# A change to a kernel

A Trainium2 kernel in raw Bass. Each change is traced through the code before it is run; then its result is given, and at the end why.

## The inputs

From the reference program:

~~~python
kernel_name = 'mk_cond_seq_d4_seqx_r4_5c7849'
~~~

The reference program's inputs, by name, type and shape:

~~~text
x: float32 [16, 256, 256]
cond_1024: float32 [16, 256]
mask_BxSxSx11_ik0: int32 [16, 256, 256, 11]
L0_cond_Wm: float32 [256, 1536]
L0_cond_bm: float32 [1536]
L0_cond_Lam_re: float32 [64]
L0_cond_Lam_im: float32 [64]
L0_cond_B_re: float32 [64, 256]
L0_cond_B_im: float32 [64, 256]
L0_cond_C_re: float32 [256, 64]
L0_cond_C_im: float32 [256, 64]
L0_cond_D_diag: float32 [256]
L0_cond_log_step: float32 [64]
L0_cond_Wc: float32 [256, 512]
L0_cond_bc: float32 [512]
L0_cond_W1: float32 [256, 1024]
L0_cond_b1: float32 [1024]
L0_cond_W2: float32 [1024, 256]
L0_cond_b2: float32 [256]
L1_cond_W_self: float32 [256, 512]
L1_cond_b_self: float32 [256]
L1_cond_w_bias: float32 [11]
L1_cond_b_bias: float32 []
L1_cond_Wq: float32 [2, 256, 256]
L1_cond_bq: float32 [2, 256]
L1_cond_Wk: float32 [2, 256, 256]
L1_cond_bk: float32 [2, 256]
L1_cond_Wout: float32 [2, 16, 16, 256]
L1_cond_bout: float32 [2, 256]
L2_cond_ada_w: float32 [256, 1536]
L2_cond_ada_b: float32 [1536]
L2_cond_ssm_w1: float32 [256, 256]
L2_cond_ssm_b1: float32 [256]
L2_cond_ssm_w2: float32 [256, 256]
L2_cond_ssm_b2: float32 [256]
L2_cond_ff_w1: float32 [256, 512]
L2_cond_ff_b1: float32 [512]
L2_cond_ff_w2: float32 [512, 256]
L2_cond_ff_b2: float32 [256]
L3_cond_norm1_w: float32 [256]
L3_cond_film1_w: float32 [256, 512]
L3_cond_film1_b: float32 [512]
L3_cond_q_w: float32 [256, 256]
L3_cond_q_b: float32 [256]
L3_cond_k_w: float32 [256, 256]
L3_cond_k_b: float32 [256]
L3_cond_v_w: float32 [256, 256]
L3_cond_v_b: float32 [256]
L3_cond_proj_w: float32 [256, 256]
L3_cond_proj_b: float32 [256]
L3_cond_norm2_w: float32 [256]
L3_cond_film2_w: float32 [256, 512]
L3_cond_film2_b: float32 [512]
L3_cond_mlp_w1: float32 [256, 1024]
L3_cond_mlp_b1: float32 [1024]
L3_cond_mlp_w2: float32 [1024, 256]
L3_cond_mlp_b2: float32 [256]
~~~

## The kernel

This version passes the check below. Parts that the changes do not touch are left out, as marked.

~~~python
from contextlib import ExitStack
import numpy as np
import concourse.bass as bass
from concourse import mybir
ALU = mybir.AluOpType
ACT = mybir.ActivationFunctionType
AX = mybir.AxisListType
F32 = mybir.dt.float32
BF16 = mybir.dt.bfloat16
I32 = mybir.dt.int32
P = 128
B = 16
NTOK = 256
T = NTOK // P
D = 256
K = D // P
STATES = 64
HEADS, DH, NONGT, LABELS = 16, 16, 20, 11
HPC = 4
CH = HEADS // HPC
HPK = P // DH
# ... lines 22 to 32 left out
NMOD = K * len(MOD)
NMOD0, NMOD2, NMOD3 = K * len(MOD0), K * len(MOD2), K * len(MOD3)
# ... lines 35 to 44 left out
BIASED = ["ff0", "ssm", "ff2"]
GATES = ["s5", "ff0", "ssm", "ff2"]
MLPS = {
    "ff0": (1024, ACT.Gelu_apprx_tanh, "layer", 1e-5),
    "ssm": (256, ACT.Gelu, "layer", 1e-6),
    "ff2": (512, ACT.Gelu_apprx_tanh, "layer", 1e-6),
    "ff3": (1024, ACT.Gelu, "rms", 1e-6),
}
# ... lines 53 to 59 stand in the diff
        def sb(name, shape, dt=F32):
            return ctx.enter_context(nc.sbuf_tensor(name, shape, dt))
        def sem(name):
            return ctx.enter_context(nc.semaphore(name))
        PS = [ctx.enter_context(nc.psum_tensor(f"bank{i}", [P, 512], F32)) for i in range(8)]
        X = sb("X", [P, B * T, D])
# ... lines 66 to 70 left out
        mod = sb("mod", [P, NMOD, B])
# ... lines 72 to 74 left out
        ident = sb("ident", [P, P])
        ident_b = sb("ident_b", [P, P], BF16)
# ... lines 77 to 79 left out
        wmod23 = arena[:, K * NMOD0 * P:].rearrange("p (k n) -> p k n", k=K)
        s5_inT = sb("s5_inT", [P, 2, K, P])
        s5_out = sb("s5_out", [P, 2, D])
        s5_diag = sb("s5_diag", [P, K, P])
# ... lines 84 to 89 left out
        W1 = {n: sb(f"{n}_w1", [P, K, MLPS[n][0]]) for n in MLPS}
        W2 = {n: sb(f"{n}_w2", [P, MLPS[n][0] // P, D]) for n in MLPS}
# ... lines 92 to 104 left out
        hT = sb("hT", [P, 2, K, NTOK])
# ... lines 106 to 110 left out
        s5_in = exT[:, 0, :, :]
# ... lines 112 to 115 left out
        gate_rows = W2["ff3"][0:B, :, :].rearrange("b (g a) d -> b g a d", a=2)
# ... lines 117 to 119 left out
        zc = gT[:, :, 4, :]
        zs = gT[:, :, 5, :]
# ... lines 122 to 145 left out
        nz = sb("nz", [P, 2, T], BF16)
# ... lines 147 to 161 left out
        L = {n: sem(f"loaded_{n}") for n in ("small", "x0", "x", "wmod0", "s5", "wmod23", "w_gat", "w_att")}
        LW = {n: sem(f"loaded_{n}") for n in MLPS}
        consts_done = sem("consts_done")
# ... lines 165 to 170 left out
        s5_in_ready = sem("s5_in_ready")
        s5_inT_psum = sem("s5_inT_psum")
        s5_ready = sem("s5_ready")
        mod23_psum = sem("mod23_psum")
        gates0_ready = sem("gates0_ready")
        gates2_ready = sem("gates2_ready")
# ... lines 177 to 179 left out
        S = {}
# ... lines 181 to 198 left out
        s5 = {k: sem(f"s5_{k}") for k in
                                ("bu_psum", "bu_ready", "rot_ready", "scan_ready", "zs_ready", "zc_ready")}
        ga = {k: sem(f"gat_{k}") for k in
                                ("adj_used", "adj_w", "lab", "cnt", "pen", "cb", "xs_ready", "nz_ready", "nz_psum",
                                 "sf_psum", "sfA_ready", "sfT_ready", "kvrep_ready", "q_psum", "q_ready", "k_psum",
                                 "KB_ready", "v_psum", "VB_ready", "s_psum", "s_biased", "smax_done", "s_shifted",
                                 "exp_done", "ssum_done", "srec_done", "w_ready", "wT_psum", "wT_ready", "bias_done")}
# ... lines 206 to 213 left out
        def wait_x(eng, n, b):
            if n == "s5":
                if isinstance(b, int) and b < 2:
                    eng.wait_ge(L["x0"], 16)
                else:
                    eng.wait_ge(L["x"], 16 * (B // 2 - 1))
# ... lines 220 to 235 left out
        def after(b, lag):
            return not isinstance(b, int) or b >= lag
        def before_end(b, ahead):
            return not isinstance(b, int) or b + ahead < B
        @block.sync
        def _(sp):
            def load(dst, src, s):
                sp.dma_start(dst, src).then_inc(s, 16)
            load(cols[:, :], A["cols"], L["small"])
            load(cond[:, :, :], A["cond"], L["small"])
            load(rows[:, :], A["rows"].partition_broadcast(P), L["small"])
# ... lines 247 to 262 stand in the diff
            def load_gate(n, g):
                def one(b, par):
# ... lines 265 to 267 left out
                    sp.dma_start(gates[:, par, :, :].rearrange("p a d -> p (a d)"),
                                 src.broadcast_to([P, 2 * D])).then_inc(gate_loaded[par], 16)
                steps(sp, one)
            sp.wait_ge(gates0_ready, 1)
            sp.dma_start(gate_dram[:, 0:4 * D], gate_rows[:, 0:2, :, :].rearrange("b g a d -> b (g a d)"))\
# ... lines 273 to 275 left out
            sp.wait_ge(gates2_ready, 1)
# ... lines 277 to 292 left out
            sp.wait_ge(S["ff0"]["x_ready"], B)
# ... lines 294 to 297 left out
            def store(b, par):
                sp.wait_ge(S["ff3"]["x_ready"], b + 1)
                if isinstance(b, int):
                    sp.dma_start(ov[:, 2 * b:2 * b + 2, :], X[:, 2 * b:2 * b + 2, :]).then_inc(stored, 16)
                else:
                    sp.dma_start(ov[:, bass.ds(b * 2, 2), :], X[:, bass.ds(b * 2, 2), :]).then_inc(stored, 16)
# ... lines 304 to 306 left out
        def _(pool):
            pool.memset(ident[:, :], 0.0).then_inc(const_step, 1)
            pool.memset(ident_b[:, :], 0.0).then_inc(const_step, 1)
# ... lines 310 to 321 left out
            pool.affine_select(out=head_mask[:, :, :], in_=head_mask[:, :, :], compare_op=ALU.is_ge, fill=0.0,
                               base=DH - 1, pattern=[[DH, HPK], [0, NONGT]], channel_multiplier=-1)\
                .then_inc(consts_done, 1)
            pool.affine_select(out=v_mask[:, :, :], in_=v_mask[:, :, :], compare_op=ALU.is_ge, fill=0.0,
                               base=NONGT - 1, pattern=[[NONGT, HPC], [0, DH]], channel_multiplier=-1)\
                .then_inc(consts_done, 1)
# ... lines 328 to 332 left out
            def add_bias(n, b, par):
                pool.wait_ge(S[n]["out_read"], b + 1)
                pool.tensor_tensor(upd[:, par, :, :], upd[:, par, :, :],
                                   gates[:, par, 1:2, :].broadcast_to([P, T, D]), ALU.add).then_inc(S[n]["upd_ready"], 1)
            def s5_step(b, par):
                pool.wait_ge(s5["bu_ready"], 2 * (b + 1))
# ... lines 339 to 341 left out
                if after(b, 2):
                    pool.wait_ge(S["s5"]["out_psum"], b - 1)
                pool.tensor_tensor(zc[:, par, :], zst[:, par, :], cosT[:, :], ALU.mult).then_inc(s5["zc_ready"], 1)
            def begin(n):
                if n in NORMS:
                    inv_std(n, 0, 0)
                    inv_std(n, 1, 1)
# ... lines 349 to 380 left out
        def _(act):
            act.wait_ge(L["small"], 16 * 5)
# ... lines 383 to 389 left out
            def modulate(n, b, par):
                s, j = S[n], NORMED.index(n)
# ... lines 392 to 398 stand in the diff
                        .then_inc(s["hT_ready"], 1)
            def hidden(n, b, par):
                s, (H, fn, _, _) = S[n], MLPS[n]
                banks = H // P // 2
                if after(b, 2):
                    act.wait_ge(s["out_psum"], b - 1)
                for j in range(banks):
                    act.wait_ge(s["hid_psum"], b * banks + (j + 1))
                    bank = PS[2 + hid_bank(banks, par, j)]
                    for i in range(2):
                        m = 2 * j + i
                        act.activation(gT[:, par, m, :], bank[:, i * NTOK:(i + 1) * NTOK], fn,
                                       bias=col(f"{n}_b1", m)).then_inc(s["hid_ready"], 1)
            def gat_copy(b, par):
                wait_x(act, "gat", b)
                if not after(b, 2):
                    act.wait_ge(prev("gat")["xT_psum"], B)
                if after(b, 2):
                    act.wait_ge(S["gat"]["xT_psum"], b - 1)
                    act.wait_ge(ga["nz_ready"], b - 1)
                for t in range(T):
                    act.activation(xn[:, par, t, :], X[:, bass.ds(b * 2 + t, 1), :].rearrange("p o d -> p (o d)"),
                                   ACT.Copy, accum_out=rsum[:, par, t:t + 1]).then_inc(ga["xs_ready"], 1)
            def gat_xT(b, par):
                act.wait_ge(S["gat"]["xT_psum"], b + 1)
                if after(b, 2):
                    act.wait_ge(ga["sf_psum"], b - 1)
                act.activation(hT[:, par, :, :].rearrange("p k n -> p (k n)"), PS[0][:, :], ACT.Copy)\
                    .then_inc(S["gat"]["hT_ready"], 1)
            def gat_self(b, par):
                act.wait_ge(ga["sf_psum"], b + 1)
                if after(b, 1):
                    act.wait_ge(ga["sfT_ready"], K * b)
                for k in range(K):
                    act.activation(sfA[:, k, :], PS[2][:, k * NTOK:(k + 1) * NTOK], ACT.Identity,
                                   bias=col("b_self", k)).then_inc(ga["sfA_ready"], 1)
            def gat_q(b, par):
                if after(b, 2):
                    act.wait_ge(ga["s_psum"], T * (b - 1))
                for d in range(2):
                    act.wait_ge(ga["q_psum"], 2 * b + (d + 1))
                    for k in range(K):
                        act.activation(QT[par][:, d, k, :], PS[3 - d][:, k * NTOK:(k + 1) * NTOK], ACT.Identity,
                                       bias=col("bq", 2 * d + k)).then_inc(ga["q_ready"], 1)
# ... lines 443 to 447 left out
            def gat_wT(b, par, t):
                if after(b, 1) and t == 0:
                    act.wait_ge(S["gat"]["out_psum"], b)
                for d in range(2):
                    act.wait_ge(ga["wT_psum"], 4 * b + (2 * t + d + 1))
                    act.activation(wT[0:HPC * NONGT, t, d, :], PS[7 - 7 * d][0:HPC * NONGT, :], ACT.Copy)\
                        .then_inc(ga["wT_ready"], 1)
            def att_qk(b, par):
                for m, (ready, psum, dst, bank, bias) in enumerate(
                        ((at["q_ready"], at["q_psum"], qT, PS[2], "q_b"), (at["k_ready"], at["k_psum"], kT, PS[3], "k_b"))):
                    act.wait_ge(psum, b + 1)
                    if after(b, 2) and m == 0:
                        act.wait_ge(at["s_psum"], b - 1)
                    for k in range(K):
                        act.activation(dst[:, par, k, :], bank[:, k * NTOK:(k + 1) * NTOK], ACT.Identity,
                                       bias=col(bias, k)).then_inc(ready, 1)
# ... lines 464 to 472 left out
            def begin(n):
                if n == "s5":
                    act.wait_ge(mod0_ready, 1)
                    modulate(n, 0, 0)
                if n == "gat":
                    act.wait_ge(mod23_psum, 2)
                    gat_copy(0, 0)
                    gat_copy(1, 1)
# ... lines 481 to 486 stand in the diff
                    att_qk(0, 0)
                def one(b, par):
                    if n == "s5" and before_end(b, 1):
                        modulate(n, b + 1, 1 - par)
                    if n in MLPS:
# ... lines 492 to 506 stand in the diff
                        att_exp(b, par)
                        if before_end(b, 1):
                            att_qk(b + 1, 1 - par)
                steps(act, one)
                if follow:
                    begin(follow)
            begin("s5")
# ... lines 514 to 516 left out
        def _(pe):
            def group(dst, pairs, inc=None):
                for i, (l, r) in enumerate(pairs):
# ... lines 520 to 525 stand in the diff
                group(PS[2][:, j * B:(j + 1) * B],
                      [(wmod0[:, k, j * P:(j + 1) * P], cond[:, k, :]) for k in range(K)])
            for g, name in enumerate(("gate_a", "gate_ff")):
# ... lines 529 to 548 stand in the diff
                    if n == "att" and after(b, 2):
                        pe.wait_ge(at["exT_ready"], b - 1)
                    if prev(n) is S["gat"] and not after(b, 1):
                        pe.wait_ge(ga["wT_ready"], 4 * B)
                for k in range(K):
                    for t in range(T):
# ... lines 555 to 568 stand in the diff
                elif n != "s5":
                    pe.wait_ge(prev(n)["out_read"], B)
                return PS[6 + par]
            def s5_in_mm(b, par):
                s = S["s5"]
# ... lines 574 to 597 stand in the diff
                pe.wait_ge(s["hT_ready"], K * (b + 1))
                for j in range(banks):
# ... lines 600 to 603 left out
                    for i in range(2):
                        m = 2 * j + i
                        group(PS[2 + hid_bank(banks, par, j)][:, i * NTOK:(i + 1) * NTOK],
                              [(W1[n][:, k, m * P:(m + 1) * P], hT[:, par, k, :]) for k in range(K)],
                              s["hid_psum"] if i else None)
            def down(n, b, par):
                s, H = S[n], MLPS[n][0]
                M = H // P
                bank = out_bank(n, b, par)
# ... lines 613 to 618 left out
            def gat_self(b, par):
                pe.wait_ge(S["gat"]["hT_ready"], b + 1)
                if after(b, 1):
                    pe.wait_ge(ga["q_ready"], 4 * b)
                for m in range(K):
                    group(PS[2][:, m * NTOK:(m + 1) * NTOK],
                          [(w_gat[:, k, m * P:(m + 1) * P], hT[:, par, k, :]) for k in range(K)],
                          ga["sf_psum"] if m == K - 1 else None)
            def gat_q(b, par, d):
                pe.wait_ge(ga["sfT_ready"], K * (b + 1))
                if d == 0 and after(b, 1):
                    pe.wait_ge(ga["VB_ready"], b)
                for m in range(K):
                    a = (1 + d) * D + m * P
                    group(PS[3 - d][:, m * NTOK:(m + 1) * NTOK],
                          [(w_gat[:, k, a:a + P], sfT[par][:, k, :]) for k in range(K)],
                          ga["q_psum"] if m == K - 1 else None)
            def gat_k(b, par):
                for d in range(2):
                    for m in range(K):
                        g = 2 * d + m
                        a = (3 + d) * D + m * P
                        group(PS[1][:, 256 + g * NONGT:256 + (g + 1) * NONGT],
                              [(w_gat[:, k, a:a + P], sfT[par][:, k, 0:NONGT]) for k in range(K)],
                              ga["k_psum"] if g == 3 else None)
            def gat_v(b, par):
                pe.wait_ge(ga["kvrep_ready"], b + 1)
                pe.wait_ge(ga["q_ready"], 4 * b + 2)
                group(PS[3][0:HPC * NONGT, :],
                      [(kvrep[:, k, :, :].rearrange("p h m -> p (h m)"), w_gat[:, k, 5 * D:7 * D]) for k in range(K)],
                      ga["v_psum"])
            def gat_scores(b, par, t):
                if t == 0:
                    pe.wait_ge(ga["KB_ready"], 4 * (b + 1))
# ... lines 653 to 657 left out
                for d in range(2):
                    for k in range(K):
                        mm = pe.matmul(PS[4 + d][:, k * HPK * NONGT:(k + 1) * HPK * NONGT],
# ... lines 661 to 663 left out
                mm.then_inc(ga["s_psum"], 1)
            def gat_wT(b, par, t):
                pe.wait_ge(ga["w_ready"], T * b + (t + 1))
                for d in range(2):
                    bank = PS[7 - 7 * d]
                    if t:
                        pe.wait_ge(ga["wT_ready"], 4 * b + (2 * t + d - 1))
                    elif not d:
                        if after(b, 1):
# ... lines 673 to 678 stand in the diff
                                          prb[t][:, h0:h0 + HPC, :].rearrange("p h m -> p (h m)"), ident[:, :])
                    tr.then_inc(ga["wT_psum"], 1)
            def gat_out(b, par):
                if after(b, 1):
                    pe.wait_ge(S["gat"]["out_read"], b)
                else:
                    pe.wait_ge(prev("gat")["out_read"], B)
                pe.wait_ge(ga["VB_ready"], b + 1)
                for t in range(T):
                    pe.wait_ge(ga["wT_ready"], 4 * b + (2 * t + 2))
                    for k in range(K):
                        pe.matmul(PS[6][:, t * D + k * P:t * D + (k + 1) * P], sfT[par][:, k, t * P:(t + 1) * P],
                                  ident[:, :], start=(k == 0), stop=False, skip_group_check=True)
                    for d in range(2):
                        for c in range(CH):
                            mm = pe.matmul(PS[6][:, t * D + c * HPC * DH:t * D + (c + 1) * HPC * DH],
                                           wT[0:HPC * NONGT, t, d, c * P:(c + 1) * P],
# ... lines 696 to 702 stand in the diff
                        pe.wait_ge(ready, K * b)
                    for m in range(K):
                        a = i * D + m * P
# ... lines 706 to 711 stand in the diff
                    pe.wait_ge(ws_ready, 2)
                for t in range(T):
                    group(PS[5][:, t * D:(t + 1) * D],
                          [(hT[:, par, k, t * P:(t + 1) * P], w_vp[:, k, :]) for k in range(K)],
                          at["v_psum"] if t == T - 1 else None)
# ... lines 717 to 725 left out
            def att_exT(b, par):
                pe.wait_ge(at["exp_done"], T * (b + 1))
                for m in range(T):
                    for t in range(T):
                        tr = pe.transpose(PS[par][:, m * NTOK + t * P:m * NTOK + (t + 1) * P],
                                          ex[:, par, t, m * P:(m + 1) * P], ident[:, :])
                tr.then_inc(at["exT_psum"], 1)
            def att_out(b, par):
                bank = out_bank("att", b, par)
                pe.wait_ge(at["v_ready"], b + 1)
                pe.wait_ge(at["exT_ready"], b + 1)
                for t in range(T):
                    group(bank[:, t * D:(t + 1) * D],
                          [(exT[:, par, m, t * P:(t + 1) * P], vp[:, par, m, :]) for m in range(T)],
# ... lines 740 to 761 stand in the diff
                           for k in range(K)])
                group(PS[5][:, 0:D], [(col("v_b", k).broadcast_to([P, P]), w_att[:, k, 3 * D:4 * D]) for k in range(K)],
                      ws_psum)
            def begin(n):
                transposes(n, 0, 0)
            def phase(n, follow):
                if n == "s5":
                    pe.wait_ge(s5_ready, 1)
                if n in MLPS:
                    pe.wait_ge(LW[n], 32)
# ... lines 772 to 784 stand in the diff
                            s5_in_mm(b, par)
                        else:
# ... lines 787 to 818 stand in the diff
                    begin(follow)
                last = (B - 1) % 2
                if n == "s5":
                    s5_out_mm(B - 1, last)
                elif n in MLPS:
                    down(n, B - 1, last)
                elif n == "gat":
                    gat_out(B - 1, last)
                else:
                    att_out(B - 1, last)
# ... lines 829 to 836 stand in the diff
            def link(ins):
                chain[0] += 1
                ins.then_inc(setup_step, 1)
                dve.wait_ge(setup_step, chain[0])
# ... lines 841 to 848 left out
            def s5_scalars():
                dve.wait_ge(L["small"], 16 * 5)
# ... lines 851 to 861 left out
            def s5_setup():
# ... lines 863 to 879 left out
                dve.wait_ge(L["s5"], 16)
                link(ts(s5_tmp[:, 0, :], s5_bc[:, 0, :], c(20)))
                link(ts(s5_tmp[:, 1, :], s5_bc[:, 0, :], c(23)))
                stt(s5_in[:, 0, :], s5_bc[:, 1, :], c(24), s5_tmp[:, 0, :], ALU.mult, ALU.add).then_inc(s5_in_ready, 1)
                stt(s5_in[:, 1, :], s5_bc[:, 1, :], c(25), s5_tmp[:, 1, :], ALU.mult, ALU.add).then_inc(s5_in_ready, 1)
                link(ts(s5_out[:, 0, :], s5_bc[:, 2, :], c(26)))
                link(ts(s5_out[:, 1, :], s5_bc[:, 3, :], -2.0))
                dve.wait_ge(consts_done, 2)
# ... lines 888 to 907 left out
                dve.wait_ge(s5_inT_psum, 1)
                dve.tensor_copy(s5_inT[:, :, :, :].rearrange("p i k n -> p (i k n)"), PS[4][:, :])\
                   .then_inc(s5_ready, 1)
# ... lines 911 to 931 left out
                link(dve.reciprocal(sig[:, :, :], sig[:, :, :]))
                dve.tensor_tensor(cond_silu[:, :, :], cond[:, :, :], sig[:, :, :], ALU.mult).then_inc(silu_ready, 1)
# ... lines 934 to 944 stand in the diff
                v = lambda name: mod[:, MOD[name]:MOD[name] + K, :]
                for name, sc_, sh in (("ssm", "scale_msa", "shift_msa"), ("ff2", "scale_mlp", "shift_mlp")):
# ... lines 947 to 949 left out
                for name, w, sc_, sh in (("att", "norm1_w", "film1_scale", "film1_shift"),
                                         ("ff3", "norm2_w", "film2_scale", "film2_shift")):
                    j, a = NORMED.index(name), COLS[w][0]
                    link(stt(MS[:, j, :, :], v(sc_), 1.0, cols[:, a:a + K].unsqueeze(2).broadcast_to([P, K, B]),
# ... lines 954 to 959 stand in the diff
            def statistics(n, b, par):
                s, (kind, eps) = S[n], NORMS[n]
                wait_x(dve, n, b)
                for t in range(T):
                    dve.bn_stats(stats[:, par, t, :], X[:, bass.ds(b * 2 + t, 1), :].rearrange("p o d -> p (o d)"))\
# ... lines 965 to 996 left out
            def modulate(n, b, par):
# ... lines 998 to 1004 left out
                for k in range(K):
                    ts(hT[:, par, k, :], PS[par][:, k * NTOK:(k + 1) * NTOK], MS[:, j, k, bass.ds(b, 1)],
                       MH[:, j, k, bass.ds(b, 1)], ALU.mult, ALU.add).then_inc(s["hT_ready"], 1)
            def gate(n, b, par):
                s = S[n]
                dve.wait_ge(s["out_psum"], b + 1)
# ... lines 1011 to 1023 left out
            def s5_rotate(b, par):
# ... lines 1025 to 1027 left out
                for i, table in enumerate((cosT, sinT)):
                    dve.tensor_tensor(bu[:, par, i, :], PS[2 + par][:, i * NTOK:(i + 1) * NTOK], table[:, :],
                                      ALU.mult).then_inc(s5["bu_ready"], 1)
            def s5_scan(b, par):
                dve.wait_ge(s5["rot_ready"], b + 1)
                if after(b, 2):
                    dve.wait_ge(s5["zc_ready"], b - 1)
                    dve.wait_ge(S["s5"]["out_psum"], b - 1)
# ... lines 1036 to 1038 left out
                dve.tensor_tensor(zs[:, par, :], zst[:, par, :], sinT[:, :], ALU.mult).then_inc(s5["zs_ready"], 1)
            def gat_nz(b, par):
                dve.wait_ge(ga["xs_ready"], T * (b + 1))
                if after(b, 2):
                    dve.wait_ge(ga["nz_psum"], b - 1)
                ts(nz[:, par, :], rsum[:, par, :], 0.0, None, ALU.not_equal).then_inc(ga["nz_ready"], 1)
            def gat_labels(b, par):
# ... lines 1046 to 1048 left out
                dve.tensor_reduce(cnt, adj[par], AX.X, ALU.add).then_inc(ga["adj_used"], 1)
                dve.wait_ge(ga["adj_w"], b + 1)
                dve.tensor_reduce(lab, adj_w, AX.X, ALU.add).then_inc(ga["lab"], 1)
# ... lines 1052 to 1057 left out
            def gat_sfT(b, par):
                dve.wait_ge(ga["sfA_ready"], K * (b + 1))
                dve.wait_ge(ga["nz_psum"], b + 1)
                if after(b, 2):
                    dve.wait_ge(S["gat"]["out_psum"], b - 1)
# ... lines 1063 to 1070 left out
            def gat_KB(b, par):
                dve.wait_ge(ga["k_psum"], b + 1)
                if after(b, 2):
                    dve.wait_ge(ga["s_psum"], T * (b - 1))
                for g in range(4):
                    stt(KB[par][:, g, :, :],
                        PS[1][:, 256 + g * NONGT:256 + (g + 1) * NONGT].unsqueeze(1).broadcast_to([P, HPK, NONGT]),
                        col("bk", g), head_mask[:, :, :], ALU.add, ALU.mult).then_inc(ga["KB_ready"], 1)
            def gat_VB(b, par):
                dve.wait_ge(ga["v_psum"], b + 1)
                if after(b, 2):
                    dve.wait_ge(S["gat"]["out_psum"], b - 1)
                M = HPC * NONGT
                dve.tensor_tensor(VB[par].rearrange("p d (c n) -> p (d c) n", c=CH),
                                  PS[3][0:M, :].rearrange("p (g n) -> p g n", n=HPC * DH),
                                  v_mask[:, :, :].rearrange("p h e -> p (h e)").unsqueeze(1)
                                  .broadcast_to([M, 2 * CH, HPC * DH]), ALU.mult).then_inc(ga["VB_ready"], 1)
            def gat_bias(b, par, t):
# ... lines 1089 to 1099 left out
                dve.tensor_reduce(smax[t], sco[t], AX.X, ALU.max).then_inc(ga["smax_done"], 1)
            def gat_sum(b, par, t):
                dve.wait_ge(ga["exp_done"], T * b + (t + 1))
                dve.tensor_reduce(ssum[t], prb[t], AX.X, ALU.add).then_inc(ga["ssum_done"], 1)
                dve.wait_ge(ga["ssum_done"], T * b + (t + 1))
                dve.reciprocal(srec[t], ssum[t]).then_inc(ga["srec_done"], 1)
            def gat_residual(b, par):
                dve.wait_ge(S["gat"]["out_psum"], b + 1)
                o = PS[6][:, :].rearrange("p (t d) -> p t d", t=T)
                dve.tensor_tensor(upd[:, par, :, :], o, bout[:, :].unsqueeze(1).broadcast_to([P, T, D]), ALU.add)\
                   .then_inc(S["gat"]["out_read"], 1)
                dve.wait_ge(S["gat"]["out_read"], b + 1)
                xb = X[:, bass.ds(b * 2, 2), :]
                stt(xb, upd[:, par, :, :], 0.0, xb, ALU.max, ALU.add).then_inc(S["gat"]["x_ready"], 1)
            def att_max(b, par):
                dve.wait_ge(at["s_psum"], b + 1)
                dve.tensor_reduce(amax[:, par, :], PS[4][:, :].rearrange("p (t m) -> p t m", t=T), AX.X, ALU.max)\
                   .then_inc(at["amax_done"], 1)
                dve.wait_ge(at["amax_done"], b + 1)
                if after(b, 2):
                    dve.wait_ge(at["exp_done"], T * (b - 1))
                ts(nmax[:, par, :], amax[:, par, :], -(D ** -0.5)).then_inc(at["nmax_done"], 1)
            def att_v(b, par):
                dve.wait_ge(at["v_psum"], b + 1)
                if after(b, 2):
                    dve.wait_ge(S["att"]["out_psum"], b - 1)
                dve.tensor_copy(vp[:, par, :, :].rearrange("p t d -> p (t d)"), PS[5][:, :]).then_inc(at["v_ready"], 1)
            def att_exT(b, par):
                dve.wait_ge(at["exT_psum"], b + 1)
                if after(b, 2):
                    dve.wait_ge(S["att"]["out_psum"], b - 1)
                dve.tensor_copy(exT[:, par, :, :].rearrange("p m n -> p (m n)"), PS[par][:, :])\
                   .then_inc(at["exT_ready"], 1)
                dve.wait_ge(at["exp_done"], T * (b + 1))
                dve.reciprocal(arec[:, par, :], asum[:, par, :]).then_inc(at["arec_done"], 1)
            def att_residual(b, par):
# ... lines 1136 to 1138 left out
                dve.wait_ge(S["att"]["out_psum"], b + 1)
# ... lines 1140 to 1144 left out
                ins.then_inc(S["att"]["out_read"], 1)
            def begin(n):
                if n in NORMS:
                    for b in range(2):
                        statistics(n, b, b)
                        normalise(n, b, b)
                    if n != "s5":
                        modulate(n, 0, 0)
                if n == "gat":
                    gat_nz(0, 0)
                    gat_nz(1, 1)
            def phase(n, follow):
                if n == "gat":
                    gat_labels(0, 0)
# ... lines 1159 to 1164 stand in the diff
                    more = before_end(b, 1)
                    if n in NORMS and before_end(b, 2):
# ... lines 1167 to 1169 left out
                    if n == "s5":
                        s5_rotate(b, par)
# ... lines 1172 to 1207 stand in the diff
                last = (B - 1) % 2
                if n in ("s5", *MLPS):
# ... lines 1210 to 1212 left out
                elif n == "gat":
                    gat_residual(B - 1, last)
                else:
                    att_residual(B - 1, last)
# ... lines 1217 to 1230 stand in the diff
    def tiles(w):
        return np.ascontiguousarray(w.reshape(-1, P, w.shape[1]).transpose(1, 0, 2))
# ... lines 1233 to 1238 left out
    a["wmod23"] = tiles(np.concatenate([g["L2_cond_ada_w"], g["L3_cond_film1_w"], g["L3_cond_film2_w"]], 1))
# ... lines 1240 to 1288 left out
~~~

## The check

Each version is built for the chip and then run in the instruction-level simulator with its race detector on. The run must end, and the outputs must be finite and agree with the reference within bounds. A version can fail by a data race, a semaphore race, a deadlock, NaN or inf, wrong values, a read of memory that it has not written, or a refusal by the build. The simulator fills memory that was never written with NaN and refuses most reads of bytes that still belong to an earlier tile.

## Change 1, to the kernel above

~~~diff
--- before.py
+++ after.py
@@ -53,7 +53,7 @@
 NORMS = {"s5": ("layer", 1e-5), "att": ("rms", 1e-6), **{n: v[2:] for n, v in MLPS.items()}}
 ORDER = ["s5", "ff0", "gat", "ssm", "ff2", "att", "ff3"]
 NORMED = [n for n in ORDER if n in NORMS]
-FIRST, TURNS = 4, 5
+FIRST, TURNS = 3, 5
 LAST = FIRST + 2 * TURNS
 def build_program(nc, A, out):
     with ExitStack() as ctx:
@@ -247,16 +247,17 @@
             load(ff3_w1[:, 0:4 * D], A["gate_bias"].partition_broadcast(B), L["small"])
             load(ff3_w1[:, 4 * D:7 * D], A["out_bias"].partition_broadcast(B), L["small"])
             load(s5_bc[:, :, :], A["s5_bc"], L["s5"])
+            xv = A["x"].rearrange("b (t p) d -> p (b t) d", p=P)
+            load(X[:, 0:4, :], xv[:, 0:4, :], L["x0"])
             load(wmod0, A["wmod0"], L["wmod0"])
-            xv = A["x"].rearrange("b (t p) d -> p (b t) d", p=P)
-            for c in range(B // 2):
-                load(X[:, 4 * c:4 * c + 4, :], xv[:, 4 * c:4 * c + 4, :], L["x" if c else "x0"])
+            for c in range(1, B // 2):
+                load(X[:, 4 * c:4 * c + 4, :], xv[:, 4 * c:4 * c + 4, :], L["x"])
             load(wmod23, A["wmod23"], L["wmod23"])
-            load(W1["ff0"][:, :, :], A["ff0_w1"], LW["ff0"])
-            load(W2["ff0"][:, :, :], A["ff0_w2"], LW["ff0"])
             load(w_gat[:, :, :], A["w_gat"], L["w_gat"])
             load(w_qpart[:, :, :], A["w_qpart"], L["w_gat"])
             load(w_att[:, :, :], A["w_att"], L["w_att"])
+            load(W1["ff0"][:, :, :], A["ff0_w1"], LW["ff0"])
+            load(W2["ff0"][:, :, :], A["ff0_w2"], LW["ff0"])
             for n in ("ssm", "ff2"):
                 load(W1[n][:, :, :], A[f"{n}_w1"], LW[n])
                 load(W2[n][:, :, :], A[f"{n}_w2"], LW[n])
@@ -392,7 +393,6 @@
                 act.wait_ge(s["xT_psum"], b + 1)
                 if after(b, 2):
                     act.wait_ge(s5["bu_psum"], b - 1)
-                    act.wait_ge(s["out_psum"], b - 1)
                 for k in range(K):
                     act.activation(hT[:, par, k, :], PS[par][:, k * NTOK:(k + 1) * NTOK], ACT.Identity,
                                    bias=MH[:, j, k, bass.ds(b, 1)], scale=MS[:, j, k, bass.ds(b, 1)])\
@@ -481,6 +481,8 @@
                     gat_xT(0, 0)
             def phase(n, follow):
                 if n == "gat":
+                    gat_xT(1, 1)
+                    gat_copy(2, 0)
                     gat_self(0, 0)
                     gat_q(0, 0)
                 if n == "att":
@@ -492,15 +494,15 @@
                         hidden(n, b, par)
                     if n == "gat":
                         if before_end(b, 1):
-                            gat_xT(b + 1, 1 - par)
+                            gat_self(b + 1, 1 - par)
+                        if before_end(b, 2):
+                            gat_xT(b + 2, par)
                         gat_exp(b, par, 0)
-                        if before_end(b, 1):
-                            gat_self(b + 1, 1 - par)
                         gat_exp(b, par, 1)
                         if before_end(b, 1):
                             gat_q(b + 1, 1 - par)
-                        if before_end(b, 2):
-                            gat_copy(b + 2, par)
+                        if before_end(b, 3):
+                            gat_copy(b + 3, 1 - par)
                         gat_wT(b, par, 0)
                         gat_wT(b, par, 1)
                     if n == "att":
@@ -520,6 +522,13 @@
                     mm = pe.matmul(dst, l, r, start=(i == 0), stop=(i == len(pairs) - 1))
                 if inc is not None:
                     mm.then_inc(inc, 1)
+            pe.wait_ge(s5_in_ready, 2)
+            pe.wait_ge(consts_done, 2)
+            for i in range(2):
+                for k in range(K):
+                    tr = pe.transpose(PS[4][:, (2 * i + k) * P:(2 * i + k + 1) * P], s5_in[:, i, k * P:(k + 1) * P],
+                                      ident[:, :])
+            tr.then_inc(s5_inT_psum, 1)
             pe.wait_ge(L["small"], 16 * 5)
             pe.wait_ge(L["wmod0"], 16)
             for j in range(NMOD0):
@@ -529,20 +538,13 @@
                 a = MOD[name] * P
                 group(PS[3][0:B, g * D:(g + 1) * D], [(cond[:, k, :], wmod0[:, k, a:a + D]) for k in range(K)],
                       mod0_psum if g else None)
-            pe.wait_ge(s5_in_ready, 2)
-            pe.wait_ge(consts_done, 2)
-            for i in range(2):
-                for k in range(K):
-                    tr = pe.transpose(PS[4][:, (2 * i + k) * P:(2 * i + k + 1) * P], s5_in[:, i, k * P:(k + 1) * P],
-                                      ident[:, :])
-            tr.then_inc(s5_inT_psum, 1)
             def transposes(n, b, par):
                 s = S[n]
                 if n == "gat":
                     pe.wait_ge(ga["xs_ready"], T * (b + 1))
                     bank = PS[0]
-                    if after(b, 2):
-                        pe.wait_ge(ga["wT_ready"], 4 * (b - 1))
+                    if after(b, 3):
+                        pe.wait_ge(ga["wT_ready"], 4 * (b - 2))
                 else:
                     pe.wait_ge(xn_ready, T * (nth(n, b) + 1))
                     bank = PS[par]
@@ -555,14 +557,14 @@
                         tr = pe.transpose(bank[:, k * NTOK + t * P:k * NTOK + (t + 1) * P],
                                           xn[:, par, t, k * P:(k + 1) * P], ident[:, :])
                 tr.then_inc(s["xT_psum"], 1)
-                if n == "gat":
-                    pe.wait_ge(ga["nz_ready"], b + 1)
-                    if after(b, 1):
-                        pe.wait_ge(ga["KB_ready"], 4 * b)
-                    for t in range(T):
-                        mm = pe.matmul(PS[1][:, t * P:(t + 1) * P], nz[:, par, t:t + 1].broadcast_to([P, P]),
-                                       ident_b[:, :], start=True, stop=True)
-                    mm.then_inc(ga["nz_psum"], 1)
+            def gat_zero_rows(b, par):
+                pe.wait_ge(ga["nz_ready"], b + 1)
+                if after(b, 1):
+                    pe.wait_ge(ga["KB_ready"], 4 * b)
+                for t in range(T):
+                    mm = pe.matmul(PS[1][:, t * P:(t + 1) * P], nz[:, par, t:t + 1].broadcast_to([P, P]),
+                                   ident_b[:, :], start=True, stop=True)
+                mm.then_inc(ga["nz_psum"], 1)
             def out_bank(n, b, par):
                 if after(b, 2):
                     pe.wait_ge(S[n]["out_read"], b - 1)
@@ -574,24 +576,25 @@
                 pe.wait_ge(s["hT_ready"], K * (b + 1))
                 if after(b, 2):
                     pe.wait_ge(s5["bu_ready"], 2 * (b - 1))
+                bank = out_bank("s5", b, par)
+                for t in range(T):
+                    for k in range(K):
+                        pe.matmul(bank[:, t * D + k * P:t * D + (k + 1) * P], hT[:, par, k, t * P:(t + 1) * P],
+                                  s5_diag[:, k, :], start=(t == 0 and k == 0), stop=False, skip_group_check=True)
                 for i in range(2):
                     group(PS[2 + par][:, i * NTOK:(i + 1) * NTOK],
                           [(s5_inT[:, i, k, :], hT[:, par, k, :]) for k in range(K)], s5["bu_psum"] if i else None)
             def s5_out_mm(b, par):
-                s = S["s5"]
-                bank = out_bank("s5", b, par)
+                bank = PS[6 + par]
                 pe.wait_ge(s5["zc_ready"], b + 1)
                 pe.wait_ge(s5["zs_ready"], b + 1)
                 for t in range(T):
                     tok = slice(t * P, (t + 1) * P)
-                    pe.matmul(bank[:, t * D:(t + 1) * D], zc[:, par, tok], s5_out[:, 0, :], start=True, stop=False,
+                    pe.matmul(bank[:, t * D:(t + 1) * D], zc[:, par, tok], s5_out[:, 0, :], start=False, stop=False,
                               skip_group_check=True)
-                    pe.matmul(bank[:, t * D:(t + 1) * D], zs[:, par, tok], s5_out[:, 1, :], start=False, stop=False,
-                              skip_group_check=True)
-                    for k in range(K):
-                        mm = pe.matmul(bank[:, t * D + k * P:t * D + (k + 1) * P], hT[:, par, k, tok],
-                                       s5_diag[:, k, :], start=False, stop=True, skip_group_check=True)
-                mm.then_inc(s["out_psum"], 1)
+                    mm = pe.matmul(bank[:, t * D:(t + 1) * D], zs[:, par, tok], s5_out[:, 1, :], start=False,
+                                   stop=True, skip_group_check=True)
+                mm.then_inc(S["s5"]["out_psum"], 1)
             def up(n, b, par):
                 s, H = S[n], MLPS[n][0]
                 banks = H // P // 2
@@ -673,6 +676,8 @@
                             pe.wait_ge(ga["wT_ready"], 4 * b)
                         else:
                             pe.wait_ge(prev("gat")["out_read"], B)
+                    elif before_end(b, 2):
+                        pe.wait_ge(S["gat"]["hT_ready"], b + 3)
                     for c in range(CH):
                         h0 = (d * HEADS + c * HPC)
                         tr = pe.transpose(bank[0:HPC * NONGT, c * P:(c + 1) * P],
@@ -696,7 +701,7 @@
                                            VB[par][:, d, c * HPC * DH:(c + 1) * HPC * DH],
                                            start=False, stop=(d == 1), skip_group_check=True)
                 mm.then_inc(S["gat"]["out_psum"], 1)
-            def att_qkv(b, par):
+            def att_qk(b, par):
                 pe.wait_ge(S["att"]["hT_ready"], K * (b + 1))
                 for i, (psum, ready, bank) in enumerate(((at["q_psum"], at["q_ready"], PS[2]), (at["k_psum"], at["k_ready"], PS[3]))):
                     if after(b, 1):
@@ -706,6 +711,7 @@
                         group(bank[:, m * NTOK:(m + 1) * NTOK],
                               [(w_att[:, k, a:a + P], hT[:, par, k, :]) for k in range(K)],
                               psum if m == K - 1 else None)
+            def att_v(b, par):
                 if after(b, 1):
                     pe.wait_ge(at["v_ready"], b)
                 else:
@@ -740,22 +746,24 @@
                           S["att"]["out_psum"] if t == T - 1 else None)
             def setup23():
                 pe.wait_ge(L["wmod23"], 16)
-                pe.wait_ge(s5["bu_ready"], 2 * B)
                 pe.wait_ge(silu_ready, 3)
+                pe.wait_ge(s5_ready, 1)
                 for j in range(NMOD2 + NMOD3):
                     c = cond_silu if j < NMOD2 else cond
-                    group(PS[2][:, j * B:(j + 1) * B], [(wmod23[:, k, j * P:(j + 1) * P], c[:, k, :]) for k in range(K)])
+                    group(PS[4][:, j * B:(j + 1) * B], [(wmod23[:, k, j * P:(j + 1) * P], c[:, k, :]) for k in range(K)])
                 pe.wait_ge(L["w_gat"], 32)
                 for m in range(K):
                     a = NMOD2 + NMOD3 + m
-                    group(PS[2][:, a * B:(a + 1) * B],
+                    group(PS[4][:, a * B:(a + 1) * B],
                           [(w_qpart[:, k, m * P:(m + 1) * P], cond[:, k, :]) for k in range(K)],
                           mod23_psum if m == K - 1 else None)
                 for g, name in enumerate(("gate_msa", "gate_mlp")):
                     a = (MOD[name] - NMOD0) * P
-                    group(PS[3][0:B, g * D:(g + 1) * D],
+                    group(PS[5][0:B, g * D:(g + 1) * D],
                           [(cond_silu[:, k, :], wmod23[:, k, a:a + D]) for k in range(K)], mod23_psum if g else None)
+            def setup_vp():
                 pe.wait_ge(L["w_att"], 16)
+                pe.wait_ge(gates2_ready, 1)
                 for m in range(K):
                     group(PS[4][:, m * D:(m + 1) * D],
                           [(w_att[:, k, 2 * D + m * P:2 * D + (m + 1) * P], w_att[:, k, 3 * D:4 * D])
@@ -772,13 +780,16 @@
                 if n == "ff0":
                     pe.wait_ge(ws_ready, 2)
                 if n == "gat":
+                    transposes(n, 1, 1)
+                    gat_zero_rows(0, 0)
                     gat_self(0, 0)
                     gat_q(0, 0, 0)
                     gat_q(0, 0, 1)
                     gat_k(0, 0)
                     gat_v(0, 0)
                 if n == "att":
-                    att_qkv(0, 0)
+                    att_qk(0, 0)
+                    att_v(0, 0)
                 def one(b, par):
                     if n == "s5" or n in MLPS:
                         if n == "s5":
@@ -787,32 +798,40 @@
                             up(n, b, par)
                         if before_end(b, 1):
                             transposes(n, b + 1, 1 - par)
+                        if n == "s5" and isinstance(b, int) and b == LAST:
+                            setup23()
+                        if n == "s5" and isinstance(b, int) and b == LAST + 1:
+                            setup_vp()
                         if after(b, 1):
                             (s5_out_mm if n == "s5" else lambda *a: down(n, *a))(b - 1, 1 - par)
                     more = before_end(b, 1)
                     if n == "gat":
+                        if more:
+                            gat_zero_rows(b + 1, 1 - par)
+                            gat_self(b + 1, 1 - par)
+                        if after(b, 1):
+                            gat_out(b - 1, 1 - par)
                         gat_scores(b, par, 0)
+                        if before_end(b, 2):
+                            transposes(n, b + 2, par)
+                        gat_scores(b, par, 1)
+                        if more:
+                            gat_q(b + 1, 1 - par, 0)
+                            gat_q(b + 1, 1 - par, 1)
+                            gat_k(b + 1, 1 - par)
+                        gat_wT(b, par, 0)
+                        if more:
+                            gat_v(b + 1, 1 - par)
+                        gat_wT(b, par, 1)
+                    if n == "att":
                         if more:
                             transposes(n, b + 1, 1 - par)
-                        gat_scores(b, par, 1)
-                        if more:
-                            gat_self(b + 1, 1 - par)
-                            gat_q(b + 1, 1 - par, 0)
-                            gat_q(b + 1, 1 - par, 1)
-                        gat_wT(b, par, 0)
-                        if more:
-                            gat_k(b + 1, 1 - par)
-                            gat_v(b + 1, 1 - par)
-                        gat_wT(b, par, 1)
-                        if more:
-                            gat_out(b, par)
-                    if n == "att":
                         att_scores(b, par)
                         if more:
-                            transposes(n, b + 1, 1 - par)
-                            att_qkv(b + 1, 1 - par)
+                            att_qk(b + 1, 1 - par)
                         att_exT(b, par)
                         if more:
+                            att_v(b + 1, 1 - par)
                             att_out(b, par)
                 steps(pe, one)
                 if follow:
@@ -829,8 +848,6 @@
             begin("s5")
             for n, follow in zip(ORDER, ORDER[1:] + [None]):
                 phase(n, follow)
-                if n == "s5":
-                    setup23()
         @block.vector
         def _(dve):
             chain = [0]
@@ -934,11 +951,11 @@
             def mods23():
                 dve.wait_ge(mod23_psum, 2)
                 a, n23 = COLS["mod"][0] + NMOD0, NMOD2 + NMOD3
-                link(dve.tensor_tensor(mod[:, NMOD0:, :], PS[2][:, 0:n23 * B].rearrange("p (j b) -> p j b", b=B),
+                link(dve.tensor_tensor(mod[:, NMOD0:, :], PS[4][:, 0:n23 * B].rearrange("p (j b) -> p j b", b=B),
                                        cols[:, a:a + n23].unsqueeze(2).broadcast_to([P, n23, B]), ALU.add))
                 link(dve.tensor_copy(qpart[:, :, :],
-                                     PS[2][:, n23 * B:(n23 + K) * B].rearrange("p (j b) -> p j b", b=B)))
-                link(dve.tensor_tensor(gate_rows[:, 2:4, 0, :], PS[3][0:B, :].rearrange("b (g d) -> b g d", g=2),
+                                     PS[4][:, n23 * B:(n23 + K) * B].rearrange("p (j b) -> p j b", b=B)))
+                link(dve.tensor_tensor(gate_rows[:, 2:4, 0, :], PS[5][0:B, :].rearrange("b (g d) -> b g d", g=2),
                                        gate_bias[:, 2:4, :], ALU.add))
                 dve.tensor_tensor(gate_rows[:, 2:4, 1, :], gate_rows[:, 2:4, 0, :], out_bias[:, 1:3, :], ALU.mult)\
                    .then_inc(gates2_ready, 1)
@@ -954,6 +971,7 @@
                              ALU.add, ALU.mult))
                     link(dve.tensor_copy(MH[:, j, :, :], v(sh)))
                 link(dve.tensor_tensor(bout[:, :], row("bout0"), row("bout1"), ALU.add))
+            def vp_weights():
                 dve.wait_ge(ws_psum, 1)
                 dve.tensor_copy(w_vp[:, :, :], PS[4][:, :].rearrange("p (k n) -> p k n", k=K)).then_inc(ws_ready, 1)
                 dve.tensor_tensor(att_row[:, :], PS[5][:, 0:D], row("proj_b"), ALU.add).then_inc(ws_ready, 1)
@@ -1159,6 +1177,7 @@
                     gat_sfT(0, 0)
                     gat_KB(0, 0)
                     gat_VB(0, 0)
+                    gat_nz(2, 0)
                 if n == "att":
                     att_v(0, 0)
                 def one(b, par):
@@ -1172,36 +1191,40 @@
                     if n in MLPS and more:
                         modulate(n, b + 1, 1 - par)
                     if n == "att":
-                        att_max(b, par)
                         if more:
                             modulate(n, b + 1, 1 - par)
+                        att_max(b, par)
+                        att_exT(b, par)
+                        if more:
+                            att_v(b + 1, 1 - par)
                     if n in NORMS and before_end(b, 2):
                         normalise(n, b + 2, par)
                     if n == "s5":
                         s5_scan(b, par)
+                        if isinstance(b, int) and b == LAST:
+                            mods23()
+                        if isinstance(b, int) and b == LAST + 1:
+                            vp_weights()
                     if n in ("s5", *MLPS) and after(b, 1):
                         gate(n, b - 1, 1 - par)
                     if n == "gat":
                         gat_bias(b, par, 0)
-                        gat_bias(b, par, 1)
                         if more:
                             gat_sfT(b + 1, 1 - par)
+                        gat_bias(b, par, 1)
+                        if after(b, 1):
+                            gat_residual(b - 1, 1 - par)
                         gat_sum(b, par, 0)
+                        if more:
+                            gat_KB(b + 1, 1 - par)
                         gat_sum(b, par, 1)
                         if more:
                             gat_labels(b + 1, 1 - par)
-                        if before_end(b, 2):
-                            gat_nz(b + 2, par)
-                        if more:
-                            gat_KB(b + 1, 1 - par)
                             gat_VB(b + 1, 1 - par)
-                            gat_residual(b, par)
-                    if n == "att":
-                        if more:
-                            att_v(b + 1, 1 - par)
-                        att_exT(b, par)
-                        if more:
-                            att_residual(b, par)
+                        if before_end(b, 3):
+                            gat_nz(b + 3, 1 - par)
+                    if n == "att" and more:
+                        att_residual(b, par)
                 steps(dve, one)
                 if follow:
                     begin(follow)
@@ -1217,14 +1240,12 @@
             s5_scalars()
             link(dve.memset(sign[0:STATES, :], 1.0))
             link(dve.memset(sign[STATES:P, :], -1.0))
+            s5_setup()
             mods0()
+            begin("s5")
             silu()
-            begin("s5")
-            s5_setup()
             for n, follow in zip(ORDER, ORDER[1:] + [None]):
                 phase(n, follow)
-                if n == "s5":
-                    mods23()
 _OUT = ((B, NTOK, D), "float32")
 def lay_out(inputs):
     g = {k: np.asarray(v) for k, v in inputs.items()}
~~~

### Trace

1. The diff, hunk by hunk.
 - FIRST goes from 4 to 3, so LAST = 3 + 10 = 13 (was 14).
 - SP: X[0:4] loads before wmod0. w_gat, w_qpart and w_att load before the ff0 weights.
 - ACT `modulate`: the wait on s5 `out_psum` is removed.
 - ACT gat: `gat_xT(1, 1)` and `gat_copy(2, 0)` move to the phase head. The loop copies b+3, transposes b+2 and runs self b+1.
 - PE: the s5_in transposes (PS[4]) move ahead of the wmod0 matmuls.
 - PE `transposes` for gat: the wT wait becomes `after(b, 3)` with 4*(b-2). The nz matmuls on PS[1] become `gat_zero_rows`.
 - PE s5: the diag matmuls move to `s5_in_mm`, with start on the first only.
 - PE `gat_wT`: a wait on `hT_ready` b+3 is added.
 - PE att: qkv is split. `setup23` moves to PS[4]/PS[5] at b = 13, and `setup_vp` runs at b = 14.
 - PE gat: the phase head and loop are reordered, with `transposes(n, 1, 1)` now before `gat_self(0, 0)`.
 - DVE: matching moves of `mods23`, `vp_weights`, `gat_residual`, `gat_nz` and `att_exT`. `s5_setup` runs before `mods0`, and `silu` after `begin("s5")`.

2. FIRST = 3. The integer trips are b = 0, 1, 2 and 13, 14, 15, and the looped ones are 3 to 12. For a looped b, `before_end(b, 3)` returns True, and 12 + 3 = 15 is still in range. `after(b, 3)` returns True, and b ≥ 3 holds. The body of `steps` is left out, so the parity of its loop is not judged.

3. Loads. None of the moved SP loads has a wait between them. `wait_x` asks L["x"] for 16*7, and c = 1..7 still gives 7 increments. This closes.

4. Setup order. PE waits for `s5_in_ready` 2 and then raises `s5_inT_psum`. DVE raises `s5_in_ready` in `s5_setup` and then waits for `s5_inT_psum`. Neither needs `mods0`, so no cycle shows in the printed lines. The ACT setup lines and part of `s5_setup` are left out.

5. s5 accumulation. `start=(t == 0 and k == 0)` clears the written bits of the whole bank. The other three diag matmuls write other columns (128:256, 256:384, 384:512) with clear bits, so they overwrite. zc and zs then add. The Trainium skill's PSUM page states exactly this rule for `first_mm`. For bank reuse, `out_bank("s5", b, par)` waits for `out_read` b-1, so gate(b-2) has read PS[6+par]. At b = 2 that is out_read 1, raised by DVE in its trip 1 after PE's out_mm(0) in PE trip 1, so there is no cycle.

6. Removed ACT wait. Does PE still read hT[par] late? All hT reads now sit in `s5_in_mm`, before its last matmul raises `bu_psum`. The skill's tensor page says matmuls complete in program order, so `bu_psum` b-1 covers trip b-2. This closes.

7. setup23 at b = 13. PS[4] last held s5_inT, and `s5_ready` covers its read. The s5 phase uses banks 0 to 3, 6 and 7. `mods23` in DVE trip 13 waits for `mod23_psum` 2, which PE raises without needing gate(12). `setup_vp` waits for `gates2_ready`, which follows the reads of PS[4] and PS[5] on DVE. ff0 waits for `ws_ready` 2. The dropped `bu_ready` 2*B wait protected PS[2]/PS[3]. ff0's `up(0)` waits for hT_ready from DVE's `modulate`, queued on DVE after s5_rotate(15). This closes too.

8. gat start, PS[0]. `transposes` for gat has only `pe.wait_ge(ga["xs_ready"], T * (b + 1))`, `bank = PS[0]`, and the wT wait under `after(b, 3)`. The att and prev-gat waits that follow are in the else branch. Every gat trip uses the same bank.
 PE issues begin("gat") = transposes(0), then down(ff0, 15), then the gat phase: `transposes(n, 1, 1)`, `gat_zero_rows(0, 0)`, `gat_self(0, 0)`.
 ACT issues gat_copy(0), gat_copy(1), gat_xT(0, 0), then in the phase gat_xT(1, 1).

9. Question: what makes transposes(1), a write of all of PS[0], wait for gat_xT(0), which reads PS[0][:, :]? Its one wait is xs_ready ≥ 4. xs_ready gains 2 in gat_copy(0) and 2 in gat_copy(1), and both precede gat_xT(0) in ACT's queue. So the value 4 is reached before ACT has begun that read. The reader's own signal is `S["gat"]["hT_ready"]` = 1. PE waits for it first in `gat_self`: `pe.wait_ge(S["gat"]["hT_ready"], b + 1)`, which stands after transposes(1).

10. Could down(ff0, 15), between the two transposes, bring the order indirectly? Five of its lines are left out. `out_bank` waits for ff0's out_read 14, from DVE gates that do not depend on gat_xT. Any hid_ready wait would concern ACT's hidden(15), queued before begin("gat"). The phase-head lines, which test s5, MLPS and ff0, add nothing for gat. In the earlier order transposes(1) stood behind gat_self(0) and scores(0, 0), hence behind hT_ready 1. The move dropped that cover. So PE's write to PS[0] for token block 1 and ACT's read for block 0 have no order. The skill's PSUM page says a TensorE write and a ScalarE read of one bank and quadrant at once is a collision.

11. Later trips. In trip b, `gat_self(b + 1)` waits for hT_ready b+2 before transposes(b+2), so gat_xT(b+1) has read PS[0]. For b = 0: hT_ready 2, then transposes(2). gat_wT with d = 1 also writes PS[0] (7-7), and its new wait for hT_ready b+3 covers gat_xT(b+2). For b ≥ 1, transposes(b+2) follows the wT copies of trip b-1 through wT_ready 4*b, that is 4*((b+2)-2). Only trip 1 is open.

12. Deadlock in the gat head. ACT gat_xT(0) needs xT_psum 1, gat_xT(1) needs xT_psum 2, and gat_copy(2) needs xT_psum 1 and nz_ready 1. `begin("gat")` on DVE supplies nz_ready, and both transposes on PE wait for xs_ready alone. DVE's gat_nz(2) needs xs_ready 6 from gat_copy(2), plus nz_psum 1 from gat_zero_rows(0). No cycle is found there.

13. att. v of trip b+1 moves after att_exT(b). PE `att_v` waits for v_ready b, raised by DVE's copy in the trip before. DVE takes att_exT(b) ahead of att_v(b+1), as PE does. No fault appears in the printed lines.

14. Weighing. The unordered pair on PS[0] exists on every run whatever the timing, since no semaphore path joins gat_xT(0) to transposes(1). A race detector should report it before any value is compared. The hidden setup lines are a lesser uncertainty. The forecast is a data race on PS[0] at the start of the gat phase.

Verdict before the run: it fails with a data race (chance of passing: 6 in 100).

### Result

The version failed with a data race.

~~~text
PsumBankConflict: PSUM bank conflict (core 0): PE WRITE(bank0) and the earlier Activation READ(bank0) both use PSUM bank 0, partitions 0-31, and nothing orders them: the earlier instruction is Activation instruction #170 and engine PE is only synchronized with Activation instructions through #169.
Prior Instruction I-967 : ACT Activation wait:S[gat_xT_psum]>=1 out=[dt.float32@hT_set:[[1024, 128], [1, 512]]] in=[dt.float32@bank0_set:[[512, 128], [1, 512]], 0, 1, 0] func=ActivationFunctionType.Copy  update:S[gat_hT_ready]++1
Current Instruction I-2408 :  PE Matmult wait:S[gat_xs_ready]>=4 out=[dt.float32@bank0_set:[[512, 128], [1, 128]]] in=[dt.float32@ident_set:[[128, 128], [1, 128]], dt.float32@xn_set+512:[[1024, 128], [1, 128]]] start_tensor_calc=True stop_tensor_calc=True is_transpose=True tile_size=(128, 128) tile_position=(0, 0) 
~~~

## Trying a fix

Steps 9 and 10 found this fault. PE I-2408 is the write of `transposes(n, 1, 1)`, waiting only for `gat_xs_ready` 4. Activation I-967, instruction #170, is the bank0 read in `gat_xT(0, 0)`; PE is synchronized through #169. A repair can supply a wait for `hT_ready` 1.

~~~diff
--- before.py
+++ after.py
@@ -781,4 +781,5 @@
                     pe.wait_ge(ws_ready, 2)
                 if n == "gat":
+                    pe.wait_ge(S["gat"]["hT_ready"], 1)
                     transposes(n, 1, 1)
                     gat_zero_rows(0, 0)
~~~

The count 1 is raised by `gat_xT(0, 0)` itself, so its read of bank0 ends before the second block is written. ACT needs only `xT_psum` 1 for it, which PE raised in `begin("gat")`, so the wait adds no cycle. Later blocks follow `gat_self`, which already waits for the preceding copy. The remaining risk is a fault hidden until now in the gat or att reordering, mainly waits on left-out lines; the printed orders appear to close. Chance of passing: 85 in 100.

The patched version passed the check.

The pass confirms that the one added wait orders the pair and that no other fault the check can see lay behind it; the patched version was not run on a chip. The patch cures the fault. It gives up the overlap of the second block's transposes with the first block's copy out of bank 0, and `gat_zero_rows(0, 0)`, which stands after them, now waits for that copy too. A wait for `hT_ready` b could instead stand in the gat branch of `transposes`, for every b from 1 on.

## Why change 1 failed

The deciding rule, from the message and the Trainium skill's PSUM page, is that two engines may not use one bank and quadrant unordered. In the starting kernel `transposes(1)` stood behind `gat_self(0, 0)`, which waits for `hT_ready` 1.

On a chip. A run on a chip could go wrong: the page says an overlapping TensorE write and ScalarE read raises `PSUM_COLLISION` and returns wrong data, and a late read would take block 1's values. Not run on a chip.

The trace in hindsight. Steps 8 and 9 decided it. Step 10 rightly saw that the move dropped the cover of `hT_ready` 1, but rested partly on five unprinted lines of `down`; the message confirms that nothing there orders the pair. Step 11's claim that only trip 1 is open is borne out for the simulator: the patched version adds a wait for that trip alone and passed. It differs from the failing one in that wait alone, so the doubts in steps 4, 12 and 13 about setup order, the gat head and att are settled for the simulator.

To carry over. When a PE write to a PSUM bank that another engine reads is moved earlier, check that something still orders it after the last read of that bank and quadrant. A wait on the write's own input does so only if the counted increments themselves come after that read.
